# A change to a kernel

A Trainium2 kernel in Tile. Each change is traced through the code before it is run; then its result is given, and at the end why.

## The inputs

From the reference program:

~~~python
kernel_name = 'mk_conv_seq_d4_conv_nhwc128_d1afa3'
~~~

The reference program's inputs, by name, type and shape:

~~~text
x: float32 [4, 64, 64, 128]
L0_conv_qkv_w: float32 [128, 384]
L0_conv_qkv_b: float32 [384]
L0_conv_proj_w: float32 [128, 128]
L0_conv_proj_b: float32 [128]
L0_conv_rpb: float32 [4, 13, 13]
L0_conv_g1_w: float32 [128, 64]
L0_conv_g1_b: float32 [64]
L0_conv_g2_w: float32 [64, 1]
L0_conv_g2_b: float32 [1]
L1_conv_gn_scale: float32 [128]
L1_conv_gn_bias: float32 [128]
L1_conv_wq: float32 [128, 128]
L1_conv_bq: float32 [128]
L1_conv_wk: float32 [128, 128]
L1_conv_bk: float32 [128]
L1_conv_wv: float32 [128, 128]
L1_conv_bv: float32 [128]
L1_conv_wo: float32 [128, 128]
L1_conv_bo: float32 [128]
L2_conv_W_left: float32 [128, 128]
L2_conv_b_left: float32 [128]
L2_conv_W_right: float32 [128, 128]
L2_conv_b_right: float32 [128]
L2_conv_W_gate: float32 [128, 128]
L2_conv_b_gate: float32 [128]
L2_conv_W_eq: float32 [128, 128]
L2_conv_b_eq: float32 [128]
L2_conv_W_out: float32 [128, 128]
L2_conv_b_out: float32 [128]
L2_conv_ln_scale: float32 [128]
L2_conv_ln_bias: float32 [128]
L3_conv_Win: float32 [128, 512]
L3_conv_conv_w: float32 [256, 1, 3, 3]
L3_conv_conv_b: float32 [256]
L3_conv_Wxproj: float32 [256, 10]
L3_conv_dt_weight: float32 [4, 256, 8]
L3_conv_A_log: float32 [1024, 1]
L3_conv_D_param: float32 [1024]
L3_conv_dt_bias: float32 [1024]
L3_conv_gamma: float32 [256]
L3_conv_beta: float32 [256]
L3_conv_Wout: float32 [256, 128]
~~~

## The kernel

This version passes the check below. Parts that the changes do not touch are left out, as marked.

~~~python
from contextlib import ExitStack
import concourse.bass as bass
import concourse.tile as tile
from concourse import mybir
from concourse.masks import make_identity
from concourse._compat import with_exitstack
F32 = mybir.dt.float32
AF = mybir.ActivationFunctionType
ALU = mybir.AluOpType
AX = mybir.AxisListType
PSUM = bass.MemoryType.PSUM
DRAM = bass.MemoryType.DRAM
P = 128
B, H, W, C = 4, 64, 64, 128
L = H * W
NT = L // P
BR, BC = 8, 16
CH = 512
NCH = L // CH
HEADS, HD, KS = 4, 32, 7
NEG = -1.0e30
GH = 64
DI = 256
RANK = 8
NDBL = RANK + 2
MA = {}
MB = {}
COL = {}
ROW = {}
def _layout(into, parts):
    at = 0
    for name, n in parts:
        into[name] = (at, at + n)
        at += n
    return at
NMA = _layout(MA, [("qkv", 384), ("proj", 128), ("g1", GH), ("wq", 128), ("wk", 128), ("right", 128), ("gate", 128),
                   ("out", 128), ("group", 128), ("wv", 128), ("wo", 128), ("left", 128), ("eq", 128), ("cmask", 64)])
NMB = _layout(MB, [("win", 512), ("wout", 256), ("wx", 2 * NDBL)])
NCOL = _layout(COL, [("bq0", 1), ("bk0", 1), ("g1b", 1), ("g2w", 1), ("gn_s", 1), ("gn_b", 1), ("bq", 1), ("bk", 1),
                     ("b_left", 1), ("b_right", 1), ("b_gate", 1), ("b_eq", 1), ("ln_s", 1), ("ln_b", 1),
                     ("conv_b", 2), ("a_log", 8), ("d", 8), ("dt_b", 8), ("gamma", 2), ("beta", 2)])
NROW = _layout(ROW, [("bv0", 128), ("proj_b", 128), ("b_out", 128), ("g2b", 1), ("bv", 128), ("bo", 128)])
RC = CH // W
def region(n, dy, dx):
    return max(0, -dy - RC * n), min(RC, H - dy - RC * n), max(0, -dx), min(W, W - dx)
@with_exitstack
def conv_seq(ctx, tc, x, mata, matb, cols, rows, rpb, dtw, convw, sel, out):
    nc = tc.nc
    xf = x.rearrange("b h w c -> b (h w) c")
    of = out.rearrange("b h w c -> b (h w) c")
    dram = ctx.enter_context(tc.tile_pool(name="dram", bufs=1, space=DRAM))
    const = ctx.enter_context(tc.tile_pool(name="const", bufs=1))
    x3_d = [dram.tile([P, L], F32, name=f"x3_d{b}") for b in range(B)]
    def stored(name):
        return [[dram.tile([P, L], F32, name=f"{name}{b}_{f}") for f in range(2)] for b in range(B)]
# ... lines 56 to 62 stand in the diff
    nc.sync.dma_start(col, cols)
# ... lines 64 to 73 stand in the diff
    tmp = ctx.enter_context(tc.tile_pool(name="tmp", bufs=2))
    sml = ctx.enter_context(tc.tile_pool(name="sml", bufs=3))
    psp = ctx.enter_context(tc.tile_pool(name="psA", bufs=1, space=PSUM))
    def ps_s(shape, name):
        return psp.tile(shape, F32, name=name, tag="s", bufs=4)
    def ps_t(shape, name):
        return psp.tile(shape, F32, name=name, tag="t", bufs=2)
    def ps_o(shape, name):
        return psp.tile(shape, F32, name=name, tag="o", bufs=2)
    nma, nrow = MA["wv"][0], ROW["bv"][0]
    ma = wp.tile([P, nma], F32, name="ma")
    nc.sync.dma_start(ma, mata[:, 0:nma])
    row = wp.tile([P, nrow], F32, name="row")
    nc.scalar.dma_start(row, rows[0:nrow].partition_broadcast(P))
    once = big.tile([P, NMA - nma + NROW - nrow], F32, name="once", tag="ring", bufs=5)
    nc.sync.dma_start(once[:, 0:NMA - nma], mata[:, nma:NMA])
    nc.scalar.dma_start(once[:, NMA - nma:], rows[nrow:NROW].partition_broadcast(P))
# ... lines 91 to 93 left out
    def rw(name, tiles=None):
        a, e = ROW[name]
        r = row[:, a:e] if e <= nrow else once[:, NMA - nma + a - nrow:NMA - nma + e - nrow]
        return r if tiles is None else r.unsqueeze(1).to_broadcast([P, tiles, r.shape[-1]])
    def ring(shape, name):
        return big.tile(shape, F32, name=name, tag="ring", bufs=5)
    def load_x(b, xt=None, tiles=(0, NT)):
        if xt is None:
            xt = ring([P, NT, C], f"x_{b}")
        src = xf[b].rearrange("(r w) c -> r w c", w=W)
# ... lines 104 to 109 left out
    t_d = [dram.tile([BC, HEADS, 2 * KS - 1, n], F32, name=f"t_d{k}") for k, n in enumerate(cols_of)]
# ... lines 111 to 114 left out
    neg = tmp.tile([4 * BC, (2 * KS - 1) * 22], F32, name="neg", tag="c512", bufs=9)
    nc.vector.memset(neg, NEG)
    for cv, n in enumerate(cols_of):
        t = t_d[cv].rearrange("q h d k -> (q h) (d k)")
        dma(t, neg[:, 0:t.shape[1]])
    for cv, n in enumerate(cols_of):
        runs = [(0, BC, 0, 3)] if cv == 1 else [(3, BC - 3, 0, 3)] if cv == 0 else [(0, BC - 3, 0, 3)]
        if cv == 0:
            runs += [(q, 1, 0, KS - 1 - q) for q in range(3)]
        if cv == 2:
            runs += [(q, 1, 12, BC - 1 - q) for q in range(BC - 3, BC)]
        nd = HEADS * (2 * KS - 1)
        for q, count, k, r in runs:
            dst = bass.AP(t_d[cv].tensor, t_d[cv].offset + q * nd * n + k, [[nd * n + 1, count], [n, nd], [1, KS]])
            src = bass.AP(rpb.tensor, rpb.offset + r, [[0, count], [2 * KS - 1, nd], [1, KS]])
            dma(dst, src)
    win = wp.tile([P, 2 * DI], F32, name="win")
    nc.sync.dma_start(win, matb[:, MB["win"][0]:MB["win"][1]])
    wx = wp.tile([P, 2, HD], F32, name="wx")
    nc.gpsimd.memset(wx, 0.0)
    cc = wp.tile([P, 2, 9], F32, name="cc0")
    for f in range(2):
        a = MB["wx"][0] + NDBL * f
# ... lines 138 to 143 stand in the diff
    nc.vector.tensor_tensor(b_le, cl("b_left"), cl("b_eq"), ALU.add)
    b_rs = wp.tile([P, 1], F32, name="b_rs")
    nc.vector.tensor_scalar(b_rs, cl("b_right"), float(W), None, ALU.mult)
    ng2b = wp.tile([P, 1], F32, name="ng2b")
    nc.vector.tensor_scalar(ng2b, rw("g2b"), -1.0, None, ALU.mult)
    sbq0 = wp.tile([P, 1], F32, name="sbq0")
    nc.vector.tensor_scalar(sbq0, cl("bq0"), HD ** -0.5, None, ALU.mult)
    ones = wp.tile([P, P], F32, name="ones")
    nc.vector.memset(ones, 1.0)
    wv_t = tmp.tile([P, P], F32, name="wv_t", tag="c512", bufs=9)
    wvo = wp.tile([P, P], F32, name="wvo")
    vrow = wp.tile([P, C], F32, name="vrow")
    bqk = wp.tile([P, 2], F32, name="bqk")
    spread = tmp.tile([P, 2, P], F32, name="spread", tag="c512", bufs=9)
    pw = ps_t([P, P], "pw")
    nc.tensor.transpose(pw, m("wv"), ident)
    nc.vector.tensor_copy(wv_t, pw)
    pw = ps_t([P, P], "pw")
    nc.tensor.matmul(pw, lhsT=wv_t, rhs=m("wo"), start=True, stop=True)
    nc.vector.tensor_copy(wvo, pw)
    nc.vector.tensor_copy(spread[:, 0, :], cl("gn_b").to_broadcast([P, P]))
    pw = ps_t([P, P], "pw")
    nc.tensor.transpose(pw, rw("bv"), ident)
    nc.vector.tensor_copy(spread[:, 1, :], pw)
    pw = ps_t([P, P], "pw")
    nc.tensor.matmul(pw, lhsT=spread[:, 0, :], rhs=wvo, start=True, stop=False)
    nc.tensor.matmul(pw, lhsT=spread[:, 1, :], rhs=m("wo"), start=False, stop=True)
    nc.vector.tensor_tensor(vrow, pw, rw("bo"), ALU.add)
    for k, name in enumerate(("q", "k")):
        pw = ps_t([P, 1], "pw")
        nc.tensor.matmul(pw, lhsT=m("w" + name), rhs=cl("gn_b"), start=True, stop=True)
        nc.vector.tensor_scalar(bqk[:, k:k + 1], pw, cl("b" + name), C ** -0.5 if k == 0 else 1.0, ALU.add, ALU.mult)
    def transpose_tiles(src, j0, dst, evac):
        pt = ps_t([P, 4, P], "pt")
        for k in range(4):
            nc.tensor.transpose(pt[:, k, :], src[:, j0 + k, :], ident)
        evac(dst, pt.rearrange("p k t -> p (k t)"))
    def reach(at, n, size):
        first = min(max(at - KS // 2, 0), size - KS)
        return first, min(max(at + n - 1 - KS // 2, 0), size - KS) + KS - first
    def edge(at, n, size):
        return 0 if at == 0 else 2 if at + n == size else 1
# ... lines 186 to 189 left out
    def fill_bias(dst, rv, cv, at):
# ... lines 191 to 193 left out
        for qr in range(BR):
            start = reach(at + qr, 1, H)[0]
            to, fr = start - first, start - (at + qr) + KS - 1
# ... lines 197 to 211 left out
    def bias_tiles():
        return [wp.tile([P, HEADS * 14 * n], F32, name=f"bias_m{k}", tag=f"bm{k}") for k, n in enumerate(cols_of)]
# ... lines 214 to 223 left out
    def layer_0(b, xt, edge_t):
# ... lines 225 to 229 left out
        gate = sml.tile([P, NT], F32, name="gate", tag="gate", bufs=2)
# ... lines 231 to 234 left out
        def take_in(n, part):
# ... lines 236 to 239 left out
            if part == 0:
                pt = ps_t([P, 4, P], "pt")
# ... lines 242 to 245 left out
            elif part == 1:
# ... lines 247 to 249 left out
                pin(nc.scalar.activation(
                    qT[:, 4 * n:4 * n + 4, :].rearrange("p b (r c) -> p r b c", c=BC), in_blocks(pq), AF.Identity,
                    bias=sbq0, scale=HD ** -0.5,
# ... lines 253 to 266 left out
            else:
                x = part_of.pop(n)
                pg = ps_s([GH, CH], "pg")
# ... lines 270 to 284 left out
        def hand_on(n):
            pt = ps_t([P, 4, P], "pt")
# ... lines 287 to 291 left out
        def bias_in(i):
            gb = tmp.tile([P, C], F32, name="gb", tag="gb")
# ... lines 294 to 296 left out
        def score(i):
# ... lines 298 to 302 left out
            if rv == 1:
                bias = bias_m[cv]
            else:
                a = HEADS * nr * sum(cols_of[0:cv])
                bias = edges[rv][:, a:a + HEADS * k.nk]
            bias = bias.rearrange("p (h k) -> p h k", h=HEADS)
            per = P // ncl if ncl * 2 * (P // ncl) >= k.nk else -(-nr // 3)
            k.tiles = []
            for g, at in enumerate(range(0, nr, per)):
                n = min(per, nr - at)
                slot = (3 * i + g) % 30
                row = (r0 + at) * W + c0
# ... lines 315 to 350 left out
        def by_key(i, g, evac):
            k = blocks[i]
            if g < len(k.tiles):
                at, n, _ = k.tiles[g]
                pt = ps_t([P, HEADS, P], "pt0")
# ... lines 356 to 372 left out
        def project(i):
            k = blocks.pop(i)
            pp = ps_o([P, C], "pp0")
            pin(nc.tensor.matmul(pp, lhsT=k.oT, rhs=m("proj"), start=True, stop=True))
            pin(nc.vector.scalar_tensor_tensor(xt[:, i, :], pp, gate[:, i:i + 1], xt[:, i, :], ALU.mult, ALU.add))
# ... lines 378 to 381 left out
        for i in range(-3, NT + 5):
# ... lines 383 to 395 left out
            n, part = divmod(i + 3, 4)
# ... lines 397 to 405 left out
    def layer_1(b, xt, hT, st, between):
# ... lines 407 to 466 left out
        def soften(k):
            mx = k.mx
            pt = ps_t([P, P], "pt1")
# ... lines 470 to 474 left out
            pb = ps_t([P, P], "pb1")
            nc.tensor.matmul(pb, lhsT=ones, rhs=dm, start=True, stop=True)
            for h in range(2):
                part = k.st[:, 16 * h:16 * h + 16, :]
# ... lines 479 to 509 left out
    def layer_2(b, xt):
# ... lines 511 to 517 left out
        def mix(n):
# ... lines 519 to 523 left out
            pg = ps_s([P, CH], "pg2")
            nc.tensor.matmul(pg, lhsT=m("gate"), rhs=xT, start=True, stop=True)
            sg = tmp.tile([P, CH], F32, name="sg", tag="c512", bufs=9)
            nc.scalar.activation(sg, pg, AF.Sigmoid, bias=cl("b_gate"))
            pl = ps_s([P, CH], "pl2")
            nc.tensor.matmul(pl, lhsT=w_le, rhs=xT, start=True, stop=True)
            o1 = tmp.tile([P, CH], F32, name="o1", tag="c512", bufs=9)
            nc.vector.scalar_tensor_tensor(o1, pl, b_le, sg, ALU.add, ALU.mult)
            nc.gpsimd.tensor_tensor(
                by_block(o1, "b r c"), by_block(o1, "b r c"), rt.unsqueeze(1).unsqueeze(3).to_broadcast([P, 4, BR, BC]), ALU.mult
            )
            xs = xt[:, 4 * n:4 * n + 4, :]
            nc.gpsimd.tensor_tensor(xs, xs, rw("b_out", 4), ALU.add)
            kept[n] = o1
        def add(n):
            o1 = kept.pop(n)
            py = ps_s([P, 4, C], "py2")
            for k in range(4):
                nc.tensor.matmul(py[:, k, :], lhsT=o1[:, bass.ts(k, P)], rhs=m("out"), start=True, stop=True)
            xs = xt[:, 4 * n:4 * n + 4, :]
            nc.vector.tensor_tensor(xs, py, xs, ALU.add)
# ... lines 545 to 550 left out
            nc.scalar.activation(rd, mv[:, :, 1], AF.Sqrt, bias=eps)
            nc.vector.reciprocal(rd, rd)
            kept[n] = mv, rd
        def norm(n):
            mv, rd = kept.pop(n)
            for k in range(4):
                x = xt[:, 4 * n + k, :]
                nc.vector.tensor_scalar(x, x, mv[:, k, 0:1], rd[:, k:k + 1], ALU.subtract, ALU.mult)
            x3 = tmp.tile([P, CH], F32, name="x3", tag="c512", bufs=9)
            transpose_tiles(
                xt, 4 * n, x3,
                lambda o, i: nc.vector.tensor_scalar(
                    in_blocks(o), by_block(i, "r b c"), cl("ln_s"), cl("ln_b"), ALU.mult, ALU.add
                ),
            )
            nc.sync.dma_start(x3_d[b][:, bass.ts(n, CH)], x3)
        return turn, mix, add, norm
    def by_image_rows(t):
        return t.rearrange("p (i j) -> p i j", j=W)
# ... lines 570 to 577 stand in the diff
        def project(i, n):
            me = n & 1
            for f in range(2):
# ... lines 581 to 587 stand in the diff
                nc.gpsimd.tensor_copy(xh[:, 1 - me, :, RC + 1, :], xh[:, me, :, 1, :])
        def project_row(i, n):
            me = n & 1
            x = tmp.tile([P, W], F32, name="xr", tag="oT")
            nc.sync.dma_start(x, x3_d[i][:, CH * n:CH * n + W])
            pi = ps_t([P, 2, W], "pr3")
            for f in range(2):
# ... lines 595 to 607 stand in the diff
            t = 3 * (dy + 1) + dx + 1
            acc = by_image_rows(accs[n & 1][:, f, :])[:, r0:r1, c0:c1]
            return acc, xh[:, n & 1, f, 1 + r0 + dy:1 + r1 + dy, c0 + dx:c1 + dx], cc[:, f, t:t + 1]
# ... lines 611 to 622 stand in the diff
                    nc.scalar.activation(by_image_rows(sums[n, f]), x, AF.Copy, scale=c)
                else:
# ... lines 625 to 651 stand in the diff
                    nc.sync.dma_start(du_d[i >> 1][f][:, lo:hi], du)
            pd = ps_t([P, P], "pd")
# ... lines 654 to 677 stand in the diff
            if i == -1:
                for c in takes[0]:
                    load(*c)
                return
            now = whole[j] if j < 8 else None
            if j < 8:
# ... lines 684 to 711 stand in the diff
    coming = layer_0(0, x_next, edge_of[0])
    ahead = [x_next]
    for b in range(B):
        xt = ahead.pop(0)
        for _ in coming:
            pass
        parts = layer_2(b, xt)
        def between(i):
            n, part = divmod(i - 6, 4)
            if i == 6 and b + 1 < B:
                ahead.append(load_x(b + 1))
            if i >= 6 and n < NCH:
                parts[part](n)
            first_part(i)
            if b + 1 < B and i == NT + 1:
                edge_of[b + 1] = edge_bias(0)
            if b + 1 < B and i == NT + 3:
                bias_m[:] = bias_tiles()
                for t, d in zip(bias_m, bias_d):
                    nc.sync.dma_start(t, d)
        first_part = front(b)
        first_part(-1)
# ... lines 734 to 746 stand in the diff
    wp = ctx.enter_context(pool("wb"))
    y_d = [
# ... lines 749 to 763 stand in the diff
    nc.scalar.activation(na, cl("a_log", n=2 * B), AF.Exp)
    nc.vector.tensor_scalar(na, na, -1.0, None, ALU.mult)
    gw = wp.tile([P, 2, C], F32, name="gw")
    bw = wp.tile([P, C], F32, name="bw")
    eps = wp.tile([P, 1], F32, name="eps")
# ... lines 769 to 781 stand in the diff
            half = bass.ts(g, L // 2)
            nc.sync.dma_start(tile[:, half], ub_d[k][f][:, half])
    def load_c(tile, k, t):
        nc.sync.dma_start(tile, bc_d[k][1 + t][0].partition_broadcast(P))
    def turned(t):
        return t.rearrange("p (i j) -> p j i", j=W)
    def at(t, order, lo, hi):
# ... lines 789 to 928 stand in the diff
                    loads.append((load_c, cb_s[i % 2], fks[i // 2][1], i & 1))
                for at_n in range(NSC):
                    n = NSC - 1 - at_n if k & 1 else at_n
                    todo.append((loads, [(f, k, 2 * half + q, n, ub_s[j % 2], cb_s[half]) for q in range(2)]))
                    loads = []
        def act(ins):
            return tc.keep_in_program_order(ins)
        def deltas(pair):
            pdt = [psp.tile([P, 2, CH], F32, name=f"pdt{j}", tag=f"dt{j}", bufs=1) for j in range(2)]
            for g in range(2):
                for j, (f, k, b, n, _, _) in enumerate(pair):
                    o, g0 = 32 * b, SC * n + CH * g
                    nc.tensor.matmul(
                        pdt[j][:, g, :], lhsT=dt[o:o + RANK, P * f:P * f + P],
                        rhs=at(dbl[o:o + RANK, :], k & 2, g0, g0 + CH), start=True, stop=True,
                    )
            parts = []
            for j, (f, k, b, n, ub, _) in enumerate(pair):
                kf = 2 * k + f
                de = sp.tile([P, SC], F32, name="de", tag="de", bufs=5)
                act(nc.scalar.activation(de, pdt[j].rearrange("p g t -> p (g t)"), AF.Softplus, bias=cl("dt_b", kf)))
                inp = sp.tile([P, SC], F32, name="inp", tag="inp", bufs=4)
                nc.gpsimd.tensor_tensor(
                    by_rows(inp), by_rows(de), at(ub, b ^ (k & 1), SC * n, SC * n + SC), ALU.mult
                )
                parts.append((de, inp))
            return parts
        def decay(step, de):
            f, k = step[0:2]
# ... lines 958 to 964 stand in the diff
            first, last = (NSC - 1, 0) if k & 1 else (0, NSC - 1)
            way = slice(None, None, -1) if k & 1 else slice(None)
            prev = 0.0 if n == first else ends[b]
            nc.vector.tensor_tensor_scan(h[:, way], h[:, way], inp[:, way], prev, ALU.mult, ALU.add)
            if n != last:
                ends[b] = sp.tile([P, 1], F32, name="end", tag="end", bufs=4)
                nc.vector.tensor_copy(ends[b], h[:, 0:1] if k & 1 else h[:, SC - 1:SC])
            c = (cb[:, ::-1] if order & 1 else cb)[:, lo:hi]
            flip = slice(None, None, -1) if b & 1 else slice(None)
            if b & 1:
                lo, hi = L - hi, L - lo
            y = ys[b][:, lo:hi]
            if k & 1:
                yo = sp.tile([P, SC], F32, name="yo", tag="yo", bufs=4)
                nc.vector.tensor_tensor(yo[:, flip], h, c, ALU.mult)
                nc.gpsimd.dma_start(y, yo, accum_op=ALU.add)
                if (f, k) != (1, 3):
                    nc.sync.dma_start(y_d[k >> 1][b][f][:, lo:hi], y)
# ... lines 983 to 989 stand in the diff
                load(*args)
            coming = deltas(after[1]) if after else None
# ... lines 992 to 998 stand in the diff
        def pin(ins):
            return tc.keep_in_program_order(ins)
        yts = [ub_s[0], cb_s[0], ub_s[1], cb_s[1]]
        gm = op.tile([P, 2, C + 1], F32, name="gm3", tag="gm3", bufs=1)
        nc.gpsimd.memset(gm[:, :, C:C + 1], 1.0 / DI)
        nc.gpsimd.tensor_copy(gm[:, :, 0:C], gw)
        chunks = [(b, n) for b in range(B) for n in range(NCH)]
        held = {}
        class Chunk:
            pass
        def load_turned(b):
            for g in range(2):
                half = bass.ts(g, L // 2)
                pin(nc.sync.dma_start(yts[b][:, half], y_d[1][b][0][:, half]))
        def load(j):
            b, n = chunks[j]
            c = held[j] = Chunk()
            c.yl = op.tile([P, 2, CH], F32, name="yl", tag="yl", bufs=4)
            c.zc = op.tile([P, 2, CH], F32, name="zc", tag="zc", bufs=4)
            lo = L - CH * (n + 1) if b & 1 else CH * n
            for f in range(2):
                pin(nc.sync.dma_start(c.yl[:, f, :], y_d[0][b][f][:, lo:lo + CH]))
                pin(nc.sync.dma_start(c.zc[:, f, :], zf_d[b][f][:, bass.ts(n, CH)]))
        def add_turned(j):
# ... lines 1023 to 1026 left out
            for f, yt in enumerate((yts[b], ys[b])):
                yn = c.yl[:, f, ::-1] if b & 1 else c.yl[:, f, :]
                yr = at(yt, 2 | b & 1, CH * n, CH * n + CH)
                if f == 0 and j % 4 == 2:
                    back_t = op.tile([P, CH], F32, name="back", tag="back", bufs=1)
                    pin(nc.scalar.copy(by_rows(back_t), yr))
                    c.sum = yn, back_t
                else:
                    nc.gpsimd.tensor_tensor(by_rows(c.yc[:, f, :]), by_rows(yn), yr, ALU.add)
        def times_gate(j):
            c = held[j]
            if c.sum is None:
                pin(nc.vector.tensor_tensor(c.yc, c.yc, c.zc, ALU.mult))
# ... lines 1040 to 1045 left out
        def project(j, p):
            c = held[j]
            if p == 0:
                c.po = []
                c.var = op.tile([P, 4, 2], F32, name="var3", tag="var3", bufs=3)
            py = psp.tile([P, 2, DI], F32, name="py", tag="y", bufs=3)
            po = psp.tile([P, 2, C + 1], F32, name="po3", tag="o", bufs=4)
            for q in range(2):
                ts = bass.ts(2 * p + q, P)
                for f in range(2):
                    pin(nc.tensor.transpose(py[:, q, P * f:P * f + P], c.yc[:, f, ts], ident))
            for q in range(2):
                ts = bass.ts(2 * p + q, P)
                for f in range(2):
                    pin(nc.tensor.matmul(po[:, q, :], lhsT=c.yc[:, f, ts], rhs=gm[:, f, :], start=(f == 0), stop=(f == 1)))
            st = op.tile([P, 6], F32, name="st3", tag="st3", bufs=3)
            pin(nc.vector.bn_stats(st, py[:, 0, :]))
            pin(nc.vector.bn_aggr(c.var[:, 2 * p, :], st))
            nm = op.tile([P, 1], F32, name="nm3", tag="nm3", bufs=3)
            pin(nc.scalar.activation(nm, po[:, 1, C:C + 1], AF.Copy, scale=-1.0 / 16))
            sq = op.tile([P, DI], F32, name="sq3", tag="sq3", bufs=2)
            pin(nc.scalar.activation(
                sq, py[:, 1, :], AF.Square, bias=nm, scale=1.0 / 16, accum_out=c.var[:, 2 * p + 1, 1:2]
            ))
            c.po.append(po)
# ... lines 1071 to 1110 left out
def packed(v):
# ... lines 1112 to 1124 left out
    sel = np.zeros((B, 32, 2, P), np.float32)
    sel[:, RANK, 0] = sel[:, RANK + 1, 1] = 1.0
    L0, L1, L2, L3 = (lambda k, i=i: v[f"L{i}_conv_{k}"] for i in range(4))
    mata = put(NMA, {
# ... lines 1129 to 1133 left out
    matb = put(NMB, {
# ... lines 1135 to 1147 left out
    dtw = np.zeros((B, 32, DI), np.float32)
    dtw[:, 0:RANK] = L3("dt_weight").transpose(0, 2, 1)
    rows = np.zeros((NROW,), np.float32)
# ... lines 1151 to 1176 left out
~~~

## The check

Each version is built for the chip and then run in the instruction-level simulator with its race detector on. The run must end, and the outputs must be finite and agree with the reference within bounds. A version can fail by a data race, a semaphore race, a deadlock, NaN or inf, wrong values, a read of memory that it has not written, or a refusal by the build. The simulator fills memory that was never written with NaN and refuses most reads of bytes that still belong to an earlier tile. Tile gives a tile its slot at its first write; tiles of one tag take their slots in the order in which the code first writes them, while other ready work may be reordered; a deadlock over slots is found when the kernel is built.

## Change 1, to the kernel above

~~~diff
--- before.py
+++ after.py
@@ -56,7 +56,9 @@
     ub_d, zf_d = stored("ub_d"), stored("zf_d")
     du_d = [[dram.tile([P, L], F32, name=f"du_d{i}_{f}") for f in range(2)] for i in range(2)]
     dbl_d = [dram.tile([NDBL, L], F32, name=f"dbl_d{b}") for b in range(B)]
-    fronts = x3_d, ub_d, zf_d, du_d, dbl_d
+    ct_d = [dram.tile([1, L], F32, name=f"ct_d{b}") for b in range(B)]
+    gw_d, bw_d = dram.tile([P, 2, C], F32, name="gw_d"), dram.tile([P, C], F32, name="bw_d")
+    fronts = x3_d, ub_d, zf_d, du_d, dbl_d, ct_d, gw_d, bw_d
     ident = const.tile([P, P], F32, name="ident")
     make_identity(nc, ident)
     col = const.tile([P, NCOL], F32, name="col")
@@ -64,10 +66,12 @@
     def cl(name, i=0, n=1, p=P):
         a = COL[name][0] + i
         return col[0:p, a:a + n]
-    layers_0_to_2(tc, xf, mata, matb, rows, rpb, convw, ident, cl, dram, *fronts)
-    layer_3(tc, of, matb, dtw, convw, sel, ident, cl, dram, *fronts)
+    layers_0_to_2(tc, xf, mata, matb, rows, rpb, convw, sel, ident, cl, dram, *fronts)
+    layer_3(tc, of, dtw, ident, cl, dram, *fronts)
 @with_exitstack
-def layers_0_to_2(ctx, tc, xf, mata, matb, rows, rpb, convw, ident, cl, dram, x3_d, ub_d, zf_d, du_d, dbl_d):
+def layers_0_to_2(
+    ctx, tc, xf, mata, matb, rows, rpb, convw, sel, ident, cl, dram, x3_d, ub_d, zf_d, du_d, dbl_d, ct_d, gw_d, bw_d
+):
     nc = tc.nc
     wp = ctx.enter_context(tc.tile_pool(name="wa", bufs=1))
     big = ctx.enter_context(tc.tile_pool(name="big", bufs=1))
@@ -138,6 +142,8 @@
         nc.sync.dma_start(wx[:, f, 0:NDBL], matb[:, a:a + NDBL])
         nc.scalar.dma_start(cc[:, f, :], convw[:, P * f:P * f + P].rearrange("t p -> p t"))
     kept_row = wp.tile([P, 2, W], F32, name="kept_row")
+    pick = wp.tile([P, P], F32, name="pick")
+    nc.sync.dma_start(pick, sel[:, 0, :])
     w_le = wp.tile([P, P], F32, name="w_le")
     nc.vector.tensor_tensor(w_le, m("left"), m("eq"), ALU.add)
     b_le = wp.tile([P, 1], F32, name="b_le")
@@ -570,8 +576,10 @@
     def front(b):
         xh = wp.tile([P, 2, 2, RC + 2, W], F32, name="xh", tag="be")
         accs = [wp.tile([P, 2, CH], F32, name=f"acc{k}", tag=f"bm{2 * k}") for k in range(2)]
-        u = wp.tile([P, 2, CH], F32, name="u0", tag="bm1")
-        x_of, parts_of, sums = {}, [], {}
+        u0 = wp.tile([P, 2, CH], F32, name="u0", tag="bm1")
+        x_of, parts_of, sums, u_of = {}, [], {}, {}
+        def at_end(i, n):
+            return i == B - 1 and n >= 4
         def load(i, n):
             x = x_of[i, n] = tmp.tile([P, CH], F32, name="xc", tag="g1")
             nc.sync.dma_start(x, x3_d[i][:, bass.ts(n, CH)])
@@ -581,7 +589,7 @@
                 pi = ps_s([P, CH], "pi")
                 nc.tensor.matmul(pi, lhsT=win[:, P * f:P * f + P], rhs=x_of[i, n], start=True, stop=True)
                 nc.scalar.copy(xh[:, me, f, 1:RC + 1, :], by_image_rows(pi))
-            if n == 4:
+            if n == 4 and i < b:
                 nc.gpsimd.tensor_copy(xh[:, me, :, 0, :], kept_row)
             elif n > 0:
                 nc.gpsimd.tensor_copy(xh[:, me, :, 0, :], xh[:, 1 - me, :, RC, :])
@@ -595,13 +603,17 @@
                 nc.tensor.matmul(pi[:, f, :], lhsT=win[:, P * f:P * f + P], rhs=x, start=True, stop=True)
             nc.scalar.copy(xh[:, 1 - me, :, RC + 1, :], pi)
             nc.gpsimd.tensor_copy(kept_row, xh[:, 1 - me, :, RC, :])
+        def silu(i, n, to, of):
+            ins = nc.scalar.activation(to, of, AF.Silu)
+            if not at_end(i, n):
+                tc.keep_in_program_order(ins)
         def gate(i, n):
             x = x_of.pop((i, n))
             for f in range(2):
                 pz = ps_s([P, CH], "pz")
                 nc.tensor.matmul(pz, lhsT=win[:, DI + P * f:DI + P * f + P], rhs=x, start=True, stop=True)
                 zf = tmp.tile([P, CH], F32, name="zf", tag="c512", bufs=9)
-                tc.keep_in_program_order(nc.scalar.activation(zf, pz, AF.Silu))
+                silu(i, n, zf, pz)
                 nc.sync.dma_start(zf_d[i][f][:, bass.ts(n, CH)], zf)
         def tap(n, f, dy, dx):
             r0, r1, c0, c1 = region(n, dy, dx)
@@ -611,12 +623,13 @@
         def begin(n, f):
             acc, x, c = tap(n, f, 0, 0)
             nc.scalar.activation(acc, x, AF.Identity, bias=cl("conv_b", f), scale=c)
-        def taps(n):
+        def taps(i, n):
             v = (1, 0) if n < NCH - 1 else (-1, 0)
-            return [v, (-1, 1), (1, -1), (1, 1)], [(-v[0], 0), (0, -1), (0, 1), (-1, -1)]
-        def multiply(n, f, which):
+            gp, ve = [v, (-1, 1), (1, -1), (1, 1)], [(-v[0], 0), (0, -1), (0, 1), (-1, -1)]
+            return (gp[:2], ve + gp[2:]) if at_end(i, n) else (gp, ve)
+        def multiply(i, n, f, which):
             for k in which:
-                dy, dx = taps(n)[0][k]
+                dy, dx = taps(i, n)[0][k]
                 acc, x, c = tap(n, f, dy, dx)
                 if k == 0:
                     sums[n, f] = tmp.tile([P, CH], F32, name="gsum", tag="c512", bufs=9)
@@ -625,27 +638,35 @@
                     p = tmp.tile([P, CH], F32, name="tp", tag="xT", bufs=4)
                     p = by_image_rows(p)[:, 0:acc.shape[1], 0:acc.shape[2]]
                     nc.scalar.activation(p, x, AF.Copy, scale=c)
-                    parts_of.append((n, f, k, p))
+                    parts_of.append((i, n, f, k, p))
         def add_parts():
-            for n, f, k, p in parts_of:
-                r0, r1, c0, c1 = region(n, *taps(n)[0][k])
+            for i, n, f, k, p in parts_of:
+                of = taps(i, n)[0]
+                r0, r1, c0, c1 = region(n, *of[k])
                 a = by_image_rows(sums[n, f])[:, r0:r1, c0:c1]
                 nc.gpsimd.tensor_tensor(a, a, p, ALU.add)
-                if k == 3:
+                if k == len(of) - 1:
                     acc = accs[n & 1][:, f, :]
                     nc.gpsimd.tensor_tensor(acc, acc, sums.pop((n, f)), ALU.add)
             parts_of.clear()
-        def add_taps(n, f):
-            for dy, dx in taps(n)[1]:
+        def add_taps(i, n, f):
+            for dy, dx in taps(i, n)[1]:
                 acc, x, c = tap(n, f, dy, dx)
                 nc.vector.scalar_tensor_tensor(acc, x, c, acc, ALU.mult, ALU.add)
-        def activate(n):
-            tc.keep_in_program_order(nc.scalar.activation(u, accs[n & 1], AF.Silu))
+        def activate(i, n, apart=False):
+            if apart:
+                u_of[i, n] = [tmp.tile([P, CH], F32, name="u1", tag="c512", bufs=9) for _ in range(2)]
+                for f in range(2):
+                    silu(i, n, u_of[i, n][f], accs[n & 1][:, f, :])
+            else:
+                u_of[i, n] = [u0[:, f, :] for f in range(2)]
+                silu(i, n, u0, accs[n & 1])
         def lower(i, n):
             lo, hi = CH * n, CH * n + CH
+            u = u_of[i, n]
             for f in range(2):
                 du = tmp.tile([P, CH], F32, name="du", tag="c512", bufs=9)
-                nc.scalar.activation(du[:, ::-1] if i & 1 else du, u[:, f, :], AF.Copy, scale=cl("d", 2 * i + f))
+                nc.scalar.activation(du[:, ::-1] if i & 1 else du, u[f], AF.Copy, scale=cl("d", 2 * i + f))
                 if i & 1:
                     nc.gpsimd.dma_start(du_d[i >> 1][f][:, L - hi:L - lo], du, accum_op=ALU.add)
                 else:
@@ -654,24 +675,82 @@
             for f in range(2):
                 for g in range(4):
                     nc.tensor.matmul(
-                        pd[HD * g:HD * g + HD, :], lhsT=wx[:, f, :], rhs=u[:, f, bass.ts(g, P)],
+                        pd[HD * g:HD * g + HD, :], lhsT=wx[:, f, :], rhs=u[f][:, bass.ts(g, P)],
                         start=(f == 0), stop=(f == 1),
                     )
             dq = tmp.tile([P, P], F32, name="dq", tag="gb")
             nc.scalar.copy(dq, pd)
             for g in range(4):
                 nc.sync.dma_start(dbl_d[i][:, lo + P * g:lo + P * g + P], dq[HD * g:HD * g + NDBL, :])
+            if at_end(i, n):
+                pb = ps_s([P, CH], "pb3")
+                for g in range(4):
+                    q = slice(HD * g, HD * g + NDBL)
+                    nc.tensor.matmul(pb[:, bass.ts(g, P)], lhsT=pick[q, :], rhs=dq[q, :], start=True, stop=True)
+                times_b(i, n, pb, nc.vector)
+                return
             bb = x_of[i, n, "b"] = tmp.tile([P, CH], F32, name="bb0", tag="c512", bufs=9)
             nc.sync.dma_start(bb, dbl_d[i][RANK:RANK + 1, lo:hi][0].partition_broadcast(P))
-        def times_b(i, n):
-            bb = x_of.pop((i, n, "b"))
+        def times_b(i, n, bb, engine):
+            for f, u in enumerate(u_of.pop((i, n))):
+                engine.tensor_tensor(u, u, bb, ALU.mult)
+                nc.sync.dma_start(ub_d[i][f][:, bass.ts(n, CH)], u)
+        def turn_c(i, part):
+            if part == 0:
+                ct = x_of["c"] = tmp.tile([W, 2, W], F32, name="ct", tag="gb")
+                nc.sync.dma_start(ct[:, 0, :], by_image_rows(dbl_d[i][RANK + 1:RANK + 2, :])[0])
+            else:
+                ct = x_of.pop("c")
+                pt = ps_t([W, W], "pt3")
+                nc.tensor.transpose(pt, ct[:, 0, :], ident[0:W, 0:W])
+                nc.scalar.copy(ct[:, 1, :], pt)
+                nc.sync.dma_start(by_image_rows(ct_d[i])[0], ct[:, 1, :])
+        def output_weights():
+            a = MB["wout"][0]
+            wo, gw, bb, bw = (tmp.tile([P, 2, C], F32, name=k, tag="c512", bufs=9) for k in ("wo3", "gw0", "bb3", "bw0"))
+            nc.sync.dma_start(wo, matb[:, a:a + 2 * C].rearrange("p (f c) -> p f c", f=2))
+            pb = ps_t([P, C], "pw3")
             for f in range(2):
-                nc.gpsimd.tensor_tensor(u[:, f, :], u[:, f, :], bb, ALU.mult)
-                nc.sync.dma_start(ub_d[i][f][:, bass.ts(n, CH)], u[:, f, :])
+                nc.vector.tensor_scalar(gw[:, f, :], wo[:, f, :], cl("gamma", f), None, ALU.mult)
+                nc.vector.tensor_copy(bb[:, f, :], cl("beta", f).to_broadcast([P, P]))
+                nc.tensor.matmul(pb, lhsT=bb[:, f, :], rhs=wo[:, f, :], start=(f == 0), stop=(f == 1))
+            nc.vector.tensor_copy(bw[:, 0, :], pb)
+            nc.vector.memset(bb[:, 0, :], 1.0 / DI)
+            pg = ps_t([P, C], "pw3")
+            for f in range(2):
+                nc.tensor.matmul(pg, lhsT=bb[:, 0, :], rhs=gw[:, f, :], start=(f == 0), stop=(f == 1))
+            for f in range(2):
+                nc.vector.tensor_tensor(gw[:, f, :], gw[:, f, :], pg, ALU.subtract)
+            nc.sync.dma_start(gw_d, gw)
+            nc.sync.dma_start(bw_d, bw[:, 0, :])
         whole = [(b - 1, 4 + j) for j in range(4)] if b > 0 else [None] * 4
         whole += [(b, j) for j in range(4)]
         takes = [[(b - 1, 4), (b - 1, 5)], [(b - 1, 6)], [(b - 1, 7)]] if b > 0 else [[], [], []]
-        takes += [[(b, j)] for j in range(4)] + [[]]
+        takes += [[(b, j)] for j in range(4)] + [[(b, 4)] if b == B - 1 else []]
+        u_at = [4 * k + 7 for k in range(6)] + [30, 32]
+        def convolve(i, n, fs, half):
+            for f in fs:
+                if half == 0:
+                    begin(n, f)
+                multiply(i, n, f, range(len(taps(i, n)[0]))[2 * half:2 * half + 2])
+            for f in fs if half else []:
+                add_taps(i, n, f)
+        def end(i):
+            c = B - 1
+            for n, at in ((5, 30), (6, 34), (7, 38)):
+                if i == at:
+                    load(c, n)
+                if i == at + 1:
+                    project(c, n)
+                    for k in (n - 1, n)[0:1 + (n == NCH - 1)]:
+                        convolve(c, k, range(2), 0)
+                        convolve(c, k, range(2), 1)
+                if i == at + 2:
+                    gate(c, n)
+            for n, at in ((4, 34), (5, 37), (6, 41), (7, 41)):
+                if i == at:
+                    activate(c, n, True)
+                    lower(c, n)
         def turn(i):
             j, r = divmod(i, 4)
             add_parts()
@@ -684,28 +763,30 @@
                 if r == 0:
                     for c in takes[j]:
                         project(*c)
-                    if j == 7:
+                    if j == 7 and b < B - 1:
                         project_row(b, 4)
-                if now:
-                    if r in (0, 2):
-                        begin(now[1], r // 2)
-                    multiply(now[1], r // 2, ((0, 1), (2, 3))[r & 1])
-                    if r in (1, 3):
-                        add_taps(now[1], r // 2)
+                if now and j < 7:
+                    convolve(*now, (r // 2,), r & 1)
+                elif now and r < 2:
+                    convolve(*now, range(2), r)
                 if r == 3:
                     for c in takes[j]:
                         gate(*c)
                     for c in takes[j + 1] if j < 7 else []:
                         load(*c)
-            for k, c in enumerate(whole):
-                at = 4 * k + 7 if k < 7 else 33
-                if c:
-                    if i == at:
-                        activate(c[1])
-                    if i == at + 1:
-                        lower(*c)
-                    if i == at + 2:
-                        times_b(*c)
+            for c, at in zip(whole, u_at):
+                if c and i == at:
+                    activate(*c, at == 32)
+                if c and i == at + 1:
+                    lower(*c)
+                if c and i == at + 2:
+                    times_b(*c, x_of.pop((*c, "b")), nc.gpsimd)
+            if b > 0 and i in (22, 24):
+                turn_c(b - 1, (i - 22) // 2)
+            if b == 0 and i == 3:
+                output_weights()
+            if b == B - 1:
+                end(i)
         return turn
     for t, d in zip(bias_m, bias_d):
         nc.sync.dma_start(d, t)
@@ -734,13 +815,13 @@
         layer_1(b, xt, *handed.pop(b), between)
         if b + 1 < B:
             coming = layer_0(b + 1, ahead[0], edge_of[b + 1])
-        for i in range(NT + 2, NT + 6):
+        for i in range(NT + 2, NT + 6 if b + 1 < B else NT + 11):
             between(i)
             if b + 1 < B:
                 next(coming)
                 next(coming)
 @with_exitstack
-def layer_3(ctx, tc, of, matb, dtw, convw, sel, ident, cl, dram, x3_d, ub_d, zf_d, du_d, dbl_d):
+def layer_3(ctx, tc, of, dtw, ident, cl, dram, x3_d, ub_d, zf_d, du_d, dbl_d, ct_d, gw_d, bw_d):
     nc = tc.nc
     def pool(name, bufs=1, **kw):
         return tc.tile_pool(name=name, bufs=bufs, reuse_waits="tile", **kw)
@@ -749,15 +830,8 @@
         [[dram.tile([P, L], F32, name=f"{name}{b}_{f}") for f in range(2)] for b in range(B)] for name in ("yn_d", "yt_d")
     ]
     z_d = [dram.tile([P, L], F32, name=f"z_d{f}") for f in range(2)]
-    bc_d = [
-        [dbl_d[b][RANK:RANK + 1, :], dbl_d[b][RANK + 1:RANK + 2, :], dram.tile([1, L], F32, name=f"ct_d{b}")]
-        for b in range(B)
-    ]
-    mb = wp.tile([P, NMB], F32, name="mb")
-    nc.sync.dma_start(mb, matb)
-    win, wout, wx = (MB[k][0] for k in ("win", "wout", "wx"))
+    bc_d = [[dbl_d[b][RANK:RANK + 1, :], dbl_d[b][RANK + 1:RANK + 2, :], ct_d[b]] for b in range(B)]
     dbl = wp.tile([P, L], F32, name="dbl")
-    done = CH * 4
     dt = wp.tile([P, DI], F32, name="dt")
     nc.sync.dma_start(dt, dtw)
     na = wp.tile([P, 2 * B], F32, name="na")
@@ -769,13 +843,11 @@
     nc.vector.memset(eps, 1e-5)
     def by_rows(t):
         return t.rearrange("p (i j) -> p i j", j=W)
-    pick = wp.tile([P, 2, P], F32, name="pick")
-    nc.sync.dma_start(pick, sel)
-    cts = [wp.tile([W, 2, W], F32, name="ct")] * B
+    ct = wp.tile([W, 2, W], F32, name="ct")
     def turn_c(b, pt):
-        nc.tensor.transpose(pt, cts[b][:, 0, :], ident[0:W, 0:W])
-        nc.scalar.copy(cts[b][:, 1, :], pt)
-        nc.sync.dma_start(by_rows(bc_d[b][2])[0], cts[b][:, 1, :])
+        nc.tensor.transpose(pt, ct[:, 0, :], ident[0:W, 0:W])
+        nc.scalar.copy(ct[:, 1, :], pt)
+        nc.sync.dma_start(by_rows(bc_d[b][2])[0], ct[:, 1, :])
     ub_s, cb_s = [wp.tile([P, L], F32, name="ub_0")], [wp.tile([P, L], F32, name="cb_0")]
     def load_ub(tile, f, k):
         for g in range(2):
@@ -789,140 +861,37 @@
         t = t[:, ::-1] if order & 1 else t
         t = turned(t) if order & 2 else t.rearrange("p (i j) -> p i j", j=W)
         return t[:, lo // W:hi // W, :]
-    taps_pe = [(0, 0), (0, -1), (0, 1)]
-    taps_ve = [(-1, 0), (-1, -1), (-1, 1), (1, 0), (1, -1), (1, 1)]
-    with pool("u", 8) as up, pool("z") as zp, pool("a", 2) as ap, pool("psB", 2, space=PSUM) as psp:
-        zs = [zp.tile([P, L], F32, name=f"zs{f}") for f in range(2)]
-        cw = ap.tile([P, 3, DI], F32, name="cw", tag="cw", bufs=1)
-        nc.sync.dma_start(cw, convw[3:6].partition_broadcast(P))
-        nc.vector.tensor_tensor(cw, cw, mb[:, win:win + DI].unsqueeze(1).to_broadcast([P, 3, DI]), ALU.mult)
-        cc = ap.tile([P, 2, 9], F32, name="cc", tag="cc", bufs=1)
-        for f in range(2):
-            nc.scalar.dma_start(cc[:, f, :], convw[:, P * f:P * f + P].rearrange("t p -> p t"))
-        x3s = {}
-        for n in range(3, NCH):
-            x3s[n] = ap.tile([P, RC, W], F32, name="x3T", tag="x3T", bufs=NCH - 3)
-            nc.sync.dma_start(x3s[n], by_rows(x3_d[B - 1][:, bass.ts(n, CH)]))
-        for f in range(2):
-            nc.vector.tensor_scalar(
-                gw[:, f, :], mb[:, wout + C * f:wout + C * f + C], cl("gamma", f), None, ALU.mult
-            )
-        pb = psp.tile([P, C], F32, name="pb", tag="d")
-        for f in range(2):
-            bb = ap.tile([P, P], F32, name="bb", tag="bb", bufs=1)
-            nc.vector.tensor_copy(bb, cl("beta", f).to_broadcast([P, P]))
-            nc.tensor.matmul(pb, lhsT=bb, rhs=mb[:, wout + C * f:wout + C * f + C], start=(f == 0), stop=(f == 1))
-        nc.vector.tensor_copy(bw, pb)
-        share = ap.tile([P, P], F32, name="share", tag="bb", bufs=1)
-        nc.vector.memset(share, 1.0 / DI)
-        pg = psp.tile([P, C], F32, name="pg3", tag="d")
-        for f in range(2):
-            nc.tensor.matmul(pg, lhsT=share, rhs=gw[:, f, :], start=(f == 0), stop=(f == 1))
-        for f in range(2):
-            nc.vector.tensor_tensor(gw[:, f, :], gw[:, f, :], pg, ALU.subtract)
-        xbs = [ap.tile([P, H, W], F32, name=f"xb{f}", tag=f"xb{f}", bufs=1) for f in range(2)]
-        us = {}
-        def project(b, n):
-            x = x3s[n]
-            for f in range(2):
-                pi = psp.tile([P, RC, W], F32, name="pi", tag="i")
-                nc.tensor.matmul(pi, lhsT=mb[:, win + P * f:win + P * f + P], rhs=x, start=True, stop=True)
-                nc.scalar.copy(xbs[f][:, RC * n:RC * n + RC, :], pi)
-                if n < 4:
-                    continue
-                pz = psp.tile([P, RC, W], F32, name="pz", tag="i")
-                nc.tensor.matmul(pz, lhsT=mb[:, win + DI + P * f:win + DI + P * f + P], rhs=x, start=True, stop=True)
-                zf = ap.tile([P, CH], F32, name="zf", tag="zf", bufs=4)
-                nc.scalar.activation(by_rows(zf), pz, AF.Silu)
-                nc.scalar.dma_start(zf_d[b][f][:, bass.ts(n, CH)], zf)
-            return x
-        def convolve(b, n, x):
-            for f in range(2):
-                xb = xbs[f]
-                pc = psp.tile([P, RC, W], F32, name="pc", tag="c", bufs=4)
-                for t, (dy, dx) in enumerate(taps_pe):
-                    r0, r1, c0, c1 = region(n, dy, dx)
-                    nc.tensor.matmul(
-                        pc[:, r0:r1, c0:c1], lhsT=cw[:, 1 + dx, P * f:P * f + P],
-                        rhs=x[:, r0:r1, c0 + dx:c1 + dx], start=(t == 0), stop=(t == 2),
-                    )
-                for dy, dx in taps_ve:
-                    r0, r1, c0, c1 = region(n, dy, dx)
-                    tap = 3 * (dy + 1) + dx + 1
-                    nc.vector.scalar_tensor_tensor(
-                        pc[:, r0:r1, c0:c1], xb[:, RC * n + r0 + dy:RC * n + r1 + dy, c0 + dx:c1 + dx],
-                        cc[:, f, tap:tap + 1], pc[:, r0:r1, c0:c1], ALU.mult, ALU.add,
-                    )
-                u = us[b, n, f] = up.tile([P, CH], F32, name="u", tag="u")
-                nc.scalar.activation(u, pc.rearrange("p r w -> p (r w)"), AF.Silu, bias=cl("conv_b", f))
-                d = cl("d", 2 * b + f)
-                zv = at(zs[f], b, CH * n, CH * n + CH)
-                du = ap.tile([P, CH], F32, name="du", tag="du", bufs=8)
-                nc.scalar.activation(du, u, AF.Copy, scale=d)
-                nc.gpsimd.tensor_tensor(zv, zv, by_rows(du), ALU.add)
-            if n % 4 == 3:
-                pd = psp.tile([P, CH], F32, name="pd", tag="d")
-                for f in range(2):
-                    for g in range(4):
-                        nc.tensor.matmul(
-                            pd[32 * g:32 * g + NDBL, :], lhsT=mb[:, wx + NDBL * f:wx + NDBL * f + NDBL],
-                            rhs=us[b, n - 3 + g, f], start=(f == 0), stop=(f == 1),
-                        )
-                for g in range(4):
-                    nc.scalar.copy(
-                        dbl[32 * b:32 * b + NDBL, bass.ts(n - 3 + g, CH)], pd[32 * g:32 * g + NDBL, :]
-                    )
-                o = 32 * b
-                for g in range(4):
-                    pb = psp.tile([P, CH], F32, name="pb3", tag="d")
-                    nc.tensor.matmul(
-                        pb, lhsT=pick[o:o + NDBL, 0, :], rhs=dbl[o:o + NDBL, bass.ts(n - 3 + g, CH)],
-                        start=True, stop=True,
-                    )
-                    times_b(b, n - 3 + g, pb, nc.vector)
-            if n == NCH - 1:
-                row = 32 * b + RANK
-                nc.sync.dma_start(dbl_d[b][RANK:NDBL, done:L], dbl[row:row + 2, done:L])
-                nc.sync.dma_start(cts[b][:, 0, :], by_rows(bc_d[b][1])[0])
-        def times_b(b, n, bb, engine):
-            for f in range(2):
-                u = us.pop((b, n, f))
-                engine.tensor_tensor(u, u, bb, ALU.mult)
-                nc.sync.dma_start(ub_d[b][f][:, bass.ts(n, CH)], u)
-        for f in range(2):
-            zt = zp.tile([P, L], F32, name="zt", tag=f"zt{f}")
-            nc.sync.dma_start(zs[f], du_d[0][f])
-            nc.sync.dma_start(zt, du_d[1][f])
-            nc.gpsimd.tensor_tensor(turned(zs[f]), turned(zs[f]), by_rows(zt), ALU.add)
-        for b in range(B):
-            n = L if b < B - 1 else done
-            nc.sync.dma_start(dbl[32 * b:32 * b + NDBL, 0:n], dbl_d[b][:, 0:n])
-        load_ub(ub_s[0], 0, 0)
-        load_c(cb_s[0], 0, 0)
-        for b in range(B - 1):
-            nc.sync.dma_start(cts[b][:, 0, :], by_rows(bc_d[b][1])[0])
-            turn_c(b, psp.tile([W, W], F32, name="pt3", tag="d"))
-        b = B - 1
-        xs = {n: project(b, n) for n in (3, 4)}
-        for n in range(4, NCH):
-            if n + 1 < NCH:
-                xs[n + 1] = project(b, n + 1)
-            convolve(b, n, xs.pop(n))
-        for f in range(2):
-            nc.sync.dma_start(z_d[f], zs[f])
+    for b in range(B):
+        nc.sync.dma_start(dbl[32 * b:32 * b + NDBL, :], dbl_d[b])
+        if b == 1:
+            load_ub(ub_s[0], 0, 0)
+            load_c(cb_s[0], 0, 0)
     SC = 2 * CH
     NSC = L // SC
     yp = ctx.enter_context(pool("y"))
     ub_s.append(yp.tile([P, L], F32, name="ub_1"))
     cb_s.append(yp.tile([P, L], F32, name="cb_1"))
     ys = [yp.tile([P, L], F32, name=f"y{b}") for b in reversed(range(B))][::-1]
+    zs, zt = ys[2:4], ub_s[1]
+    def load_z(f, part):
+        nc.sync.dma_start(zt if part else zs[f], du_d[part][f])
+    def add_z(f):
+        nc.vector.tensor_tensor(turned(zs[f]), turned(zs[f]), by_rows(zt), ALU.add)
+        for g in range(4):
+            quarter = bass.ts(g, L // 4)
+            nc.sync.dma_start(z_d[f][:, quarter], zs[f][:, quarter])
+    for f, part in ((0, 0), (0, 1), (1, 0)):
+        load_z(f, part)
+    nc.sync.dma_start(gw, gw_d)
+    nc.sync.dma_start(bw, bw_d)
+    nc.sync.dma_start(ct[:, 0, :], by_rows(bc_d[B - 1][1])[0])
     with pool("s", 2) as sp, pool("psC", 2, space=PSUM) as psp:
         todo = []
         fks = [(f, k) for f in range(2) for k in range(B)]
         for j, (f, k) in enumerate(fks):
             for half in range(2):
                 loads = []
-                if half == 0 and j + 1 < len(fks):
+                if half == (j == 0) and j + 1 < len(fks):
                     loads.append((load_ub, ub_s[(j + 1) % 2], *fks[j + 1]))
                 i = 2 * j + half + 1
                 if i < 2 * len(fks):
@@ -958,7 +927,7 @@
             h = psp.tile([P, SC], F32, name="h", tag="h")
             act(nc.scalar.activation(h, de, AF.Exp, scale=na[:, 2 * k + f:2 * k + f + 1]))
             return h
-        ends = {}
+        ends, late = {}, []
         def back(f, k, b, n, ub, cb, inp, h):
             order = b ^ (k & 1)
             lo, hi = SC * n, SC * (n + 1)
@@ -983,7 +952,7 @@
             else:
                 nc.vector.tensor_tensor(y[:, flip], h, c, ALU.mult)
                 if b >> 1 == k >> 1:
-                    nc.gpsimd.dma_start(y, z_d[f][:, lo:hi], accum_op=ALU.add)
+                    late.append((y, z_d[f][:, lo:hi]))
         parts = deltas(todo[0][1])
         for j, ((loads, pair), after) in enumerate(zip(todo, todo[1:] + [None])):
             for load, *args in loads:
@@ -992,7 +961,16 @@
             hs = [decay(step, de) for step, (de, _) in zip(pair, parts)]
             for step, (_, inp), h in zip(pair, parts, hs):
                 back(*step, inp, h)
-            if j == 1:
+            for _ in range(2 if j > 3 else 0):
+                if late:
+                    y, z = late.pop(0)
+                    nc.gpsimd.dma_start(y, z, accum_op=ALU.add)
+            if j == 2:
+                add_z(0)
+                load_z(1, 1)
+            if j == 3:
+                add_z(1)
+            if j == 5:
                 turn_c(B - 1, psp.tile([P, 2, CH], F32, name="pt3", tag="dt0", bufs=1)[0:W, 0, 0:W])
             parts = coming
     with pool("o", 2) as op, pool("psD", 2, space=PSUM) as psp:
~~~

### Trace

1. Hunks in order.
- Top level: `ct_d`, `gw_d`, `bw_d` become shared DRAM tiles; `sel` goes to `layers_0_to_2`.
- `pick` [P, P] in `wa`, from `sel[:, 0, :]`.
- `front`: `u0` (tag `bm1`), `u_of`, `at_end` (image 3, chunks 4 to 7).
- `project`: `kept_row` used only for `i < b`.
- `silu`: unpinned at the end.
- `taps`, `multiply`, `add_parts`, `add_taps`: two GpSimd taps and six VectorE taps at the end.
- `activate`: two `u1` tiles (tag `c512`, 9 slots) when `apart`.
- `lower`: at the end, four matmuls into `pb3` (tag `s`, [P, 512], one bank), then `times_b` on VectorE.
- `turn_c` (tags `gb`, `t`), `output_weights` (four `c512` tiles, tag `t`).
- Schedule: `takes`, `u_at`, `convolve`, `end`; last loop runs to i = 42.
- `layer_3`: pool block removed; `zs`, `zt` alias `ys[2:4]`, `ub_s[1]`; `late` delays the z accumulates; `turn_c` at j = 5.

2. Row halo for b = 3. `project(3, 3)` runs at i = 24 (`takes[6]`). `takes[7] = [(3, 4)]` is loaded at i = 27 and projected at i = 28: me = 0, `i < b` is false, so row 0 of half 0 comes from half 1 row RC (chunk 3), and the trailing copy fills chunk 3's row RC + 1. `convolve(3, 3)` follows at i = 28, 29. Half 0 held chunk 2, convolved at i = 24 to 27, before the overwrite. In `end`, chunk 5 is projected at 31 and chunk 4 convolved; 6 at 35 with chunk 5; 7 at 39 with chunks 6 and 7. Each convolved chunk has both halos, and chunk 7 needs none below, since `region` cuts it.

3. Accumulators. Is `accs[n & 1]` rewritten before its Silu? Chunk 2 (acc0): last `add_parts` at 28, activated at `u_at[6]` = 30; chunk 4 begins at 31. Chunk 3 (acc1): last parts added at 30, activated 32; chunk 5 begins at 35. Chunk 4: parts at 32, activated 34; chunk 6 begins 39. Chunk 5: parts 36, activated 37; chunk 7 begins 39. Chunks 6, 7: parts 40, activated 41. `u0`: chunk 1 at 27, 28, 29; chunk 2 at 30, 31, 32; chunk 3 uses `u1`. No overlap.

4. Tap split at the end. `range(2)[0:2]` gives k = 0, 1; `range(2)[2:4]` is empty. k = 0 writes the whole `gsum` with tap v, which is full size for (1, 0) at n < 7 and (-1, 0) at n = 7. k = 1 is `len(of) - 1` and pops the sum. Centre + 2 + 6 = 9 taps, none twice.

5. Slots of `c512`. At i = 39 four `gsum` tiles live until 40. At 41: two `u1`, two `du`, released by `times_b` before the second pair matters. At 32 to 34, in `front`: `u1` ×2 (chunk 3, to 34), `zf` ×2, `du` ×2, `bb0` (33 to 34), then `u1` ×2 and `du` ×2 at 34, traced after `times_b(3, 3)`. Every release is traced within nine allocations in the printed lines; left-out lines are not counted. Tag `gb` (2 slots): `ct` is held from 22 to 24, with one `dq` at 24 traced before part 1, so two are live and `ct`'s release needs no third. `ct` [64, 2, 64] is 512 bytes a partition, the size of `gb`.

6. `turn_c(b - 1, 0)` at i = 22 reads row 9 of `dbl_d[b - 1]`; its last chunk, `whole[3]`, is lowered at 19 + 1 = 20. Written first. Images 0, 1, 2 are turned here, image 3 at j = 5; `ct_d[2]` is first loaded by `load_c` for i = 4 or 5 of the c sequence, `ct_d[3]` later than todo step 5. `output_weights` repeats the removed arithmetic; the memset of `bb[:, 0, :]` follows the matmuls that read it, a dependency Tile tracks.

7. `pb3`. The loop is `q = slice(HD * g, HD * g + NDBL)` and `nc.tensor.matmul(pb[:, bass.ts(g, P)], lhsT=pick[q, :], rhs=dq[q, :], start=True, stop=True)`. With HD = 32, NDBL = 10:
- g = 0: operand partitions 0 to 9, columns 0 to 127.
- g = 1: partitions 32 to 41, columns 128 to 255.
- g = 2: 64 to 73, columns 256 to 383.
- g = 3: 96 to 105, columns 384 to 511.
Values are right: `sel[:, RANK, 0] = 1` picks row 8 in every block of 32, and `dq` rows 32g + 8 hold B for positions 128g onward. Repeated `start=True` clears bits only, and nothing accumulates. `pb` is 512 fp32 = 2048 bytes, a single bank, and each output covers all 128 partitions.

8. Do these four writes collide? The Trainium skill, "TensorE: Matmul & The Clock Gate", states that the row tile position follows the operands' start partition and that matmuls in distinct row groups run concurrently, starting about 4 ns apart. These are rows 0, 32, 64, 96, back to back, all ready once `dq` is copied. The Trainium skill, "PSUM — Partial Sum Buffer", states that different row tiles may not access one bank at the same time, that software must synchronise them, and that such writes raise the collision error. Tile gives two TensorE instructions queue order only; in-order completion does not keep the writes apart. Disjoint columns do not help, since the rule is per bank and quadrant. The removed code allocated `pb = psp.tile(...)` inside the g loop with one fixed row `o`, so it had no such pair. The neighbouring `pd` matmuls differ by column tile, on separate quadrants, which is allowed. No line separates the four: a PSUM bank conflict, first at i = 34, `lower(3, 4)`, and again at 37 and twice at 41.

9. `layer_3`, remaining places. `zt` = `ub_s[1]` is last read by `add_z(1)` at step 3; `half == (j == 0)` moves the load of `ub_s[1]` to step 4 (NSC = 4), after it, and k = 1 reads it from step 8. `zs` = `ys[2]`, `ys[3]` are stored to `z_d` at steps 2 and 3 and overwritten by `back` from step 4 (b = 2, 3). `late`: k = 0, b = 0, 1 queue 8 entries in steps 0 to 3; steps 4 to 7 pop 8, before k = 1 accumulates at step 8. For k = 2, steps 20 to 23 push two and pop two. `deltas` for step 4 is traced in step 3 and reads `ub_s[0]` only. `turn_c` at j = 5 takes `dt0` after the Softplus of the coming pair, which needs a `de` slot freed by work already traced. All closed.

10. Space. `pick` adds 512 bytes to `wa`; the total cannot be formed from the printed lines. `layer_3` shrinks by `mb`, its own `pick` and the removed pools.

11. Weighing. The schedule, the slots and the values close. The fault found is step 8, present on every run from i = 34 of image 3, before `layer_3` starts. A refusal for space would come earlier but is not shown by any printed line. The forecast is a PSUM bank conflict among the four `pb3` matmuls, reported as a data race.

Verdict before the run: it fails with a data race (chance of passing: 22 in 100).

### Result

The version failed with a data race.

~~~text
PsumBankConflict: PSUM bank conflict (core 0): PE WRITE(pb3_28495) and the earlier PE WRITE(pb3_28495) both use PSUM bank 5, partitions 0-31, and nothing orders them: the earlier instruction is PE instruction #13682 and engine PE is only synchronized with PE instructions through #13681. PSUM collision: two Tensor Engine matmuls from different row tiles (stationary operands at SBUF partitions 0 and 32, tiling mode 32x128) write the same PSUM bank quadrant (partitions 0-127 and 0-127) without ordering. The PE array runs different row tiles of one tiling mode concurrently; on trn2 this is NRT error 1004 (PSUM_COLLISION) at 4 or more fp32 columns per matmul and silently wrong sums at 1-2 columns.
Prior Instruction I-28496 :  PE Matmult wait:S[Activation_49]>=3051 out=[dt.float32@pb3_28495_set:[[512, 128], [1, 128]]] in=[dt.float32@dq_28489_set:[[128, 10], [1, 128]], dt.float32@pick_159_set:[[128, 10], [1, 128]]] start_tensor_calc=True stop_tensor_calc=True tile_size=(32, 128) tile_position=(0, 0) 
Current Instruction I-28497 :  PE Matmult out=[dt.float32@pb3_28495_set+128:[[512, 128], [1, 128]]] in=[dt.float32@dq_28489_set+4096:[[128, 10], [1, 128]], dt.float32@pick_159_set+4096:[[128, 10], [1, 128]]] start_tensor_calc=True stop_tensor_calc=True tile_size=(32, 128) tile_position=(32, 0) 
~~~

## Trying a fix

Step 8 found this: instructions I-28496 and I-28497 are `pb3` for g = 0 and g = 1, row tiles 0 and 32, both in bank 5. Each row tile needs its own PSUM tile. Multiplying each quarter at once keeps the four-slot tag `s` sufficient.

~~~diff
--- before.py
+++ after.py
@@ -684,9 +684,13 @@
                 nc.sync.dma_start(dbl_d[i][:, lo + P * g:lo + P * g + P], dq[HD * g:HD * g + NDBL, :])
             if at_end(i, n):
-                pb = ps_s([P, CH], "pb3")
                 for g in range(4):
                     q = slice(HD * g, HD * g + NDBL)
-                    nc.tensor.matmul(pb[:, bass.ts(g, P)], lhsT=pick[q, :], rhs=dq[q, :], start=True, stop=True)
-                times_b(i, n, pb, nc.vector)
+                    pb = ps_s([P, P], "pb3")
+                    nc.tensor.matmul(pb, lhsT=pick[q, :], rhs=dq[q, :], start=True, stop=True)
+                    for f in range(2):
+                        part = u[f][:, bass.ts(g, P)]
+                        nc.vector.tensor_tensor(part, part, pb, ALU.mult)
+                for f, done in enumerate(u_of.pop((i, n))):
+                    nc.sync.dma_start(ub_d[i][f][:, bass.ts(n, CH)], done)
                 return
             bb = x_of[i, n, "b"] = tmp.tile([P, CH], F32, name="bb0", tag="c512", bufs=9)
~~~

The four row tiles now write four PSUM tiles, and two live tiles never share a bank. A reused slot waits for the VectorE multiplies, which themselves wait for the earlier matmul. No bank is added, because tag `s` keeps its four slots, and the eight quarter products cover both `u1` tiles once. The remaining risk is a fault in the late schedule or in `layer_3` that the stop at `pb3` hid; steps 2 to 6 and 9 argue against one. Chance of passing: 78 in 100.

The patched version passed the check.

The patched version passed, so the check found no fault in the late schedule or `layer_3` behind the stop at `pb3`; it was not run on a chip. The patch cures the fault: concurrent row tiles now write separate PSUM tiles. In each of chunks 4 to 7 of image 3 it gives up the two wide `times_b` products, which become eight quarter products. "Each row tile needs its own PSUM tile" names one cure; a common row tile is another.

## Why change 1 failed

The rule stands in the Trainium skill, "PSUM — Partial Sum Buffer": different row tiles must not write one bank in the same quadrant at the same time, and software has to separate them. Before the change, the loop took a new `pb3` tile for each g and read every operand from one row `o`, so there was a single row tile. A chip would be harmed too: at 128 columns per matmul the page gives error 1004.

The trace in hindsight. Steps 7 and 8 decided it, with the right cause; the message confirms the pair g = 0, 1. It does not name the chunk, but by the schedule i = 34 is the first.

Step 5 is wrong where it has `times_b` release the two `du` tiles: their last use is their own DMA, which `lower` issues before it calls `times_b`. Step 9 is wrong where it says k = 1 reads `ub_s[1]` "from step 8": `coming = deltas(after[1])` traces that first read in step 7, still after the load in step 4.

Step 5's slot count did not cover the left-out lines, and step 10 left space open. The build succeeded, which settles both.

To carry over. When several matmuls write one PSUM bank, as column slices of one tile do, list each matmul's operand start partition. Different row tiles that write the same bank and quadrant at the same time collide even on disjoint columns. A PSUM tile each, a common row tile, or a wait between them keeps them apart.
